# A change to a kernel

A Trainium2 kernel in raw Bass for eight cores. Each change is traced through the code before it is run; then its result is given, and at the end why.

## The inputs

From the reference program:

~~~python
kernel_name = 'mk_prb_d1_jaxref_1024_d5c7aa'
def setup_inputs(seed: int = 0):
    np.random.seed(seed)
    _w = jnp.asarray
    def _L0_attn_setup():
        import jax, jax.numpy as jnp
        import numpy as np
        B, S, D_IN, D_OUT, H = (4, 2048, 1024, 1024, 16)
        HD = D_OUT // H
        key = jax.random.key(seed)
        ks = jax.random.split(key, 6)
        s = 1.0 / np.sqrt(D_IN)
        return {'x': jax.random.normal(ks[0], (B, S, D_IN), dtype=jnp.float32), 'Wq': jax.random.uniform(ks[1], (D_IN, D_OUT), jnp.float32, -s, s), 'Wk': jax.random.uniform(ks[2], (D_IN, D_OUT), jnp.float32, -s, s), 'Wv': jax.random.uniform(ks[3], (D_IN, D_OUT), jnp.float32, -s, s), 'Wo': jax.random.uniform(ks[4], (D_OUT, D_OUT), jnp.float32, -s, s), 'bo': jax.random.uniform(ks[5], (D_OUT,), jnp.float32, -s, s)}
    _L0_attn_in = _L0_attn_setup()
    def _L0_ffn_setup():
        import jax, jax.numpy as jnp
        import numpy as np
        H = 1024
        I = 512
        E = 8
        K = 2
        SI = I * 2
        B, S = (2, 1024)
        def _mlp(x, gw, uw, dw):
            return jax.nn.silu(x @ gw.T) * (x @ uw.T) @ dw.T
        key = jax.random.key(seed)
        ks = jax.random.split(key, 9)
        s = 0.02
        return {'x': jax.random.normal(ks[0], (B, S, H), jnp.float32), 'gate_w': jax.random.normal(ks[1], (E, H), jnp.float32) * s, 'lb_bias': jnp.zeros((E,), jnp.float32), 'expert_gate_w': jax.random.normal(ks[2], (E, I, H), jnp.float32) * s, 'expert_up_w': jax.random.normal(ks[3], (E, I, H), jnp.float32) * s, 'expert_down_w': jax.random.normal(ks[4], (E, H, I), jnp.float32) * s, 'shared_gate_w': jax.random.normal(ks[5], (SI, H), jnp.float32) * s, 'shared_up_w': jax.random.normal(ks[6], (SI, H), jnp.float32) * s, 'shared_down_w': jax.random.normal(ks[7], (H, SI), jnp.float32) * s}
    _L0_ffn_in = _L0_ffn_setup()
    _d = {
        "L0_attn_x": _L0_attn_in["x"],
        "L0_attn_Wq": _L0_attn_in["Wq"],
        "L0_attn_Wk": _L0_attn_in["Wk"],
        "L0_attn_Wv": _L0_attn_in["Wv"],
        "L0_attn_Wo": _L0_attn_in["Wo"],
        "L0_attn_bo": _L0_attn_in["bo"],
        "L0_ffn_gate_w": _L0_ffn_in["gate_w"],
        "L0_ffn_lb_bias": _L0_ffn_in["lb_bias"],
        "L0_ffn_expert_gate_w": _L0_ffn_in["expert_gate_w"],
        "L0_ffn_expert_up_w": _L0_ffn_in["expert_up_w"],
        "L0_ffn_expert_down_w": _L0_ffn_in["expert_down_w"],
        "L0_ffn_shared_gate_w": _L0_ffn_in["shared_gate_w"],
        "L0_ffn_shared_up_w": _L0_ffn_in["shared_up_w"],
        "L0_ffn_shared_down_w": _L0_ffn_in["shared_down_w"],
    }
    _x0 = _d["L0_attn_x"]
    _d["L0_attn_x"] = jax.random.normal(jax.random.fold_in(jax.random.key(seed), 1), (2, 8192, 1024), dtype=_x0.dtype)
    del _x0
    return _d
~~~

## The kernel

This version passes the check below. Parts that the changes do not touch are left out, as marked.

~~~python
import numpy as np
import concourse.bass as bass
import concourse.bacc as bacc
import concourse.mybir as mybir
from concourse.bass_utils import run_bass_kernel_spmd
from contextlib import ExitStack
F32 = mybir.dt.float32
BF16 = mybir.dt.bfloat16
I32 = mybir.dt.int32
U32 = mybir.dt.uint32
AF = mybir.ActivationFunctionType
ALU = mybir.AluOpType
AX = mybir.AxisListType
D = 1024
NH = 16
HD = 64
NE = 8
IE = 512
EXP_SHIFT = 2.0
LN_EPS = 1e-5
def units_of(g):
    units = [[(kt, 0, 0)] for kt in range(16 * g)]
    units.append([(16 * g, 0, 0)])
    for a in range(1, 8):
        units.append([(16 * g + a, 32 * a, 0), (16 * g + 16 - a, 512 - 32 * a, 512 - 32 * a)])
    units.append([(16 * g + 8, 256, 0)])
    return units
class SelfCount:
    def __init__(self, eng, sem):
        self.eng = eng
        self.sem = sem
        self.n = 0
    def inc(self, ins):
        ins.then_inc(self.sem, 1)
        self.n += 1
    def settle(self):
        self.eng.wait_ge(self.sem, self.n)
def build_nc(S=8192):
    T = S // 4
    PFX = S
    NKT = PFX // 128
    NQT = T // 128
    NQB = T // 512
    NCH = S // 512
    NCHO = T // 512
    NT = 2 * S // 128
    NBLK = (2 * T - NE) // 256 + NE
    WE = 24 * IE
    UNITS = [units_of(g) for g in range(NQB)]
    NU = [len(u) for u in UNITS]
    NUH = sum(NU)
    NGRP = 8 * NQB
    nc = bacc.Bacc("TRN2", target_bir_lowering=False,
                   dynamic_dma_scratch_size=16384)
    x_b = nc.dram_tensor("x_b", [NCH, 128, 8 * 512], F32, kind="ExternalInput")
    x_o = nc.dram_tensor("x_o", [NCH, 128, 8 * 512], F32, kind="ExternalInput")
    x_own = nc.dram_tensor("x_own", [T, D], F32, kind="ExternalInput")
    wq = nc.dram_tensor("wq", [128, 8 * D], F32, kind="ExternalInput")
    wk = nc.dram_tensor("wk", [128, 8 * D], F32, kind="ExternalInput")
    wv = nc.dram_tensor("wv", [128, 8 * D], F32, kind="ExternalInput")
    wo = nc.dram_tensor("wo", [128, 8 * D], F32, kind="ExternalInput")
    bo = nc.dram_tensor("bo", [1, D], F32, kind="ExternalInput")
    gwT = nc.dram_tensor("gwT", [128, 8 * NE], F32, kind="ExternalInput")
    lb = nc.dram_tensor("lb", [1, NE], F32, kind="ExternalInput")
    wexp = nc.dram_tensor("wexp", [NE, 128, WE], F32, kind="ExternalInput")
    sgwT = nc.dram_tensor("sgwT", [128, 8 * 2 * IE], F32, kind="ExternalInput")
    suwT = nc.dram_tensor("suwT", [128, 8 * 2 * IE], F32, kind="ExternalInput")
    sdwT = nc.dram_tensor("sdwT", [128, 8 * D], F32, kind="ExternalInput")
    msk = nc.dram_tensor("msk", [128, 32], F32, kind="ExternalInput")
    y = nc.dram_tensor("y", [T, D], F32, kind="ExternalOutput")
    k_spill = nc.dram_tensor("k_spill", [8, 128, PFX], BF16, kind="Internal")
    v_spill = nc.dram_tensor("v_spill", [8, 128, NKT * 128], BF16, kind="Internal")
    wgu_d = nc.dram_tensor("wgu_d", [NE * 128, 16 * IE], BF16, kind="Internal")
    wdn_d = nc.dram_tensor("wdn_d", [NE * 128, 8 * IE], BF16, kind="Internal")
    xs = nc.dram_tensor("xs", [NBLK * 256, D], BF16, kind="Internal")
    ys = nc.dram_tensor("ys", [NBLK * 256, D], F32, kind="Internal")
    xsT_d = nc.dram_tensor("xsT_d", [NBLK, 128, 8 * 256], BF16, kind="Internal")
    r_spill = nc.dram_tensor("r_spill", [T, D], F32, kind="Internal")
    es = ExitStack()
    def sb(st, name, shape, dtype):
        return st.enter_context(nc.sbuf_tensor(name, shape, dtype))
    def ps(st, name, shape, dtype=F32):
        return st.enter_context(nc.psum_tensor(name, shape, dtype))
    def sem(name):
        return es.enter_context(nc.semaphore(name))
    ones_mat = sb(es, "ones_mat", [128, 128], BF16)
    ones_col_f = sb(es, "ones_col_f", [128, 1], F32)
    ones_row_f = sb(es, "ones_row_f", [1, 128], F32)
    ones_blk = sb(es, "ones_blk", [128, 32], BF16)
    sel_f = sb(es, "sel_f", [128, 128], F32)
    msk_sb = sb(es, "msk_sb", [128, 32], BF16)
    ones_row_bf = sb(es, "ones_row_bf", [1, 128], BF16)
    eps_col = sb(es, "eps_col", [128, 1], F32)
    lb_sb = sb(es, "lb_sb", [1, NE], F32)
    m1o = sb(es, "m1o", [128, NQT * NE], BF16)
    m2o = sb(es, "m2o", [128, NQT * NE], BF16)
    rs_o = sb(es, "rs_o", [128, NQT], F32)
    nm_o = sb(es, "nm_o", [128, NQT], F32)
    idx1 = sb(es, "idx1", [128, NQT], U32)
    idx2 = sb(es, "idx2", [128, NQT], U32)
    widx = sb(es, "widx", [128, NBLK], U32)
    coef1 = sb(es, "coef1", [128, NQT], F32)
    coef2 = sb(es, "coef2", [128, NQT], F32)
    ctmp = sb(es, "ctmp", [128, NQT * NE], F32)
    sc_row = sb(es, "sc_row", [1, 16], F32)
    wmean_row = sb(es, "wmean_row", [1, NE], F32)
    xn_own = sb(es, "xn_own", [128, 8 * T], BF16)
    QW = 8 * T + 8 * D
# ... lines 109 to 147 left out
        same = sb(m, "same", [128, NBLK], F32)
        mmo = sb(m, "mmo", [128, NQT * NE], BF16)
        nb8 = sb(m, "nb8", [128, NE], F32)
        cum8 = sb(m, "cum8", [128, NE], F32)
        off8 = sb(m, "off8", [128, NE], F32)
        tnm = sb(m, "tnm", [128, NT], F32)
        tvar = sb(m, "tvar", [128, NT], F32)
        trs = sb(m, "trs", [128, NT], F32)
        tr1 = sb(m, "tr1", [128, NT], F32)
        tr2 = sb(m, "tr2", [128, NT], F32)
        wsum = sb(m, "wsum", [128, 16], F32)
        lgt = xc[0]
        sgt = xc[1]
        m1t = x2[0][:, 0:NT * NE]
        m2t = x2[1][:, 0:NT * NE]
        pos = nm_sb[:, 0:NQT * NE]
        tot = nm_sb[:, NQT * NE:2 * NQT * NE]
        pk = nm_sb[:, 2 * NQT * NE:2 * NQT * NE + 2 * NQT]
        rs_t = nm_sb[:, 288:288 + 4 * NQT]
        nm_t = nm_sb[:, 288 + 4 * NQT:288 + 8 * NQT]
        base = rs_sb[:, 0:(NQT + 1) * NE]
        psSt = ps(m, "psSt", [128, 512])
        psM1 = ps(m, "psM1", [128, 512])
        psM2 = ps(m, "psM2", [128, 512])
        psTt = ps(m, "psTt", [128, 512])
        psK = [ps(m, f"psK{i}", [128, 512]) for i in range(2)]
        psV = [ps(m, f"psV{i}", [128, 512]) for i in range(2)]
    cw = sb(es, "cw", [128, 8 * T + 8 * D], BF16)
    ctxT = cw[:, 0:8 * T]
    wo_sb = cw[:, 8 * T:8 * T + 8 * D]
    with ExitStack() as m:
        l_sb = sb(m, "l_sb", [128, 512], F32)
        rl_sb = sb(m, "rl_sb", [128, 512], F32)
        xf = [sb(m, f"xf{i}", [128, D], F32) for i in range(2)]
        kring, vring = [], []
        for i in range(2):
            kring.append(sb(m, f"kring{i}", [128, PFX], BF16))
            vring.append(sb(m, f"vring{i}", [128, PFX], BF16))
        xt = [wq_sb[:, (5 + i) * 1024:(6 + i) * 1024] for i in range(3)]
        xst = wq_sb[:, 5 * 1024:7 * 1024]
        pt = [wq_sb[:, i * 1024:(i + 1) * 1024] for i in range(5)]
        psO = [ps(m, f"psO{i}", [128, 512]) for i in range(2)]
        psL = [ps(m, f"psL{i}", [128, 512]) for i in range(2)]
        psS = [ps(m, f"psS{i}", [128, 1024]) for i in range(2)]
    with ExitStack() as m:
        wgu = [qw[:, i * 16 * IE:(i + 1) * 16 * IE] for i in range(2)]
        wdn = [qw[:, (32 + 8 * i) * IE:(40 + 8 * i) * IE] for i in range(2)]
        sgw = cw[:, 0:8 * 2 * IE]
        suw = cw[:, 8 * 2 * IE:16 * 2 * IE]
        sdw = cw[:, 16 * 2 * IE:16 * 2 * IE + 8 * D]
        xr = [sb(m, f"xr{i}", [128, D], F32) for i in range(3)]
        xsT = [sb(m, f"xsT{i}", [128, 8 * 256], BF16) for i in range(2)]
        sg_buf = [sb(m, f"sg{i}", [128, 512], BF16) for i in range(2)]
        h_sb = [sb(m, f"h{i}", [128, 4 * 256], BF16) for i in range(2)]
        ysb = [sb(m, f"ysb{i}", [128, D], F32) for i in range(4)]
        hs_sb = [sb(m, f"hs{i}", [128, 8 * 512], BF16) for i in range(2)]
        gat = [sb(m, f"gat{i}", [128, D], F32) for i in range(4)]
        bo_sb = sb(m, "bo_sb", [1, D], BF16)
        xr = xr + gat
        psGx = [ps(m, f"psGx{i}", [128, 512]) for i in range(2)]
        psUx = [ps(m, f"psUx{i}", [128, 512]) for i in range(2)]
        psD = [ps(m, f"psD{i}", [128, 512]) for i in range(2)]
        psY = psD
        psWM = ps(m, "psWM", [128, NE])
    s_const = sem("s_const")
    s_sel = sem("s_sel")
    s_gw = sem("s_gw")
    s_smallw = sem("s_smallw")
    s_cs = sem("s_cs")
    s_csb = sem("s_csb")
    s_x0 = [sem(f"s_x0{i}") for i in range(2)]
    s_xb = [sem(f"s_xb{i}") for i in range(2)]
    s_xr = [sem(f"s_xr{i}") for i in range(2)]
    s_sq = sem("s_sq")
    s_strip = sem("s_strip")
    s_st = sem("s_st")
    s_bc = sem("s_bc")
    s_tt = sem("s_tt")
    s_ttc = sem("s_ttc")
    s_var = sem("s_var")
    s_std = sem("s_std")
    s_nrm = sem("s_nrm")
    s_xn = sem("s_xn")
    s_own = sem("s_own")
    s_wk = sem("s_wk")
    s_wv = sem("s_wv")
    s_wq = sem("s_wq")
    s_kmm = sem("s_kmm")
    s_kev = sem("s_kev")
    s_kst = [sem(f"s_kst{i}") for i in range(2)]
    s_vmm = sem("s_vmm")
    s_vev = sem("s_vev")
    s_vst = [sem(f"s_vst{i}") for i in range(2)]
    s_rvar = sem("s_rvar")
    s_rstd = sem("s_rstd")
    s_lg = sem("s_lg")
    s_sig = sem("s_sig")
    s_rt = sem("s_rt")
    s_ws = sem("s_ws")
    s_sc = sem("s_sc")
    s_wmean = sem("s_wmean")
    s_mm = sem("s_mm")
    s_disp = sem("s_disp")
    s_mmo = sem("s_mmo")
    s_cum = sem("s_cum")
    s_cumc = sem("s_cumc")
    s_idx = sem("s_idx")
    s_xf = [sem(f"s_xf{i}") for i in range(2)]
    s_xt = sem("s_xt")
    s_scat = [sem(f"s_scat{i}") for i in range(3)]
    s_zero = sem("s_zero")
    s_xst = sem("s_xst")
    s_xsd = sem("s_xsd")
    s_wbf = sem("s_wbf")
    s_ring = [sem(f"s_ring{i}") for i in range(2)]
    s_smm = sem("s_smm")
    s_exp = sem("s_exp")
    s_msk = sem("s_msk")
    s_pav = sem("s_pav")
    s_grp = sem("s_grp")
    s_lc = sem("s_lc")
    s_lb = sem("s_lb")
    s_rl = sem("s_rl")
    s_ctx = sem("s_ctx")
    s_xl = [sem(f"s_xl{i}") for i in range(7)]
    s_xst3 = [sem(f"s_xst3{i}") for i in range(7)]
    s_wo = sem("s_wo")
    s_bo = sem("s_bo")
    s_o = sem("s_o")
    s_r = sem("s_r")
    s_wmb = sem("s_wmb")
    s_coef = sem("s_coef")
    s_wgu = [sem(f"s_wgu{i}") for i in range(2)]
    s_wdn = [sem(f"s_wdn{i}") for i in range(2)]
    s_xsT = [sem(f"s_xsT{i}") for i in range(2)]
    s_gu = sem("s_gu")
    s_silu = sem("s_silu")
    s_h = sem("s_h")
    s_d = sem("s_d")
    s_ya = sem("s_ya")
    s_yv = sem("s_yv")
    s_yst = [sem(f"s_yst{i}") for i in range(4)]
    s_shw = sem("s_shw")
    s_shd = sem("s_shd")
    s_gat = [sem(f"s_gat{i}") for i in range(2)]
    s_c1 = sem("s_c1")
    s_c2 = sem("s_c2")
    NEV = (NBLK + 1) // 2
    def block_of(b):
        return b // 2 + NEV * (b % 2)
# ... lines 298 to 300 left out
    def beside(b):
        at, of = max(b - 4, 0), NBLK - 4
        return pieces[len(pieces) * at // of:len(pieces) * (at + 1) // of] if b >= 4 else []
    def slot(k):
        return k % 7 if k < NQT else (k - NQT) % 3
    def used(k):
        return sum(1 for i in range(k + 1) if slot(i) == slot(k))
# ... lines 308 to 319 left out
    def at_of(idx):
        ci = idx // 2
        if idx % 2 == 0:
            return max(2 * ci - 1, 0)
        return min(2 * ci + 2, 2 * NCH - 1)
    def own_loads(ci):
        return 16 * (ci // 2 + ci % 2)
    def unit0(q):
        return (q // NQB) * NUH + sum(NU[:q % NQB])
    def masked0(q, u):
        return 9 * q + u - (NU[q % NQB] - 9)
    def pool_program(g):
        def load_x(ci):
            g.dma_start(out=xch[ci % 2][:, :],
                        in_=bass.AP(x_b, ci * 128 * 4096, [[4096, 128], [1, 4096]])
                        ).then_inc(s_xb[ci % 2], 16)
        def load_r(ci):
            g.dma_start(out=xoth[ci % 2],
                        in_=bass.AP(x_o, ci * 128 * 4096, [[4096, 128], [1, 4096]])
                        ).then_inc(s_xr[ci % 2], 16)
        def load_half(dst, src, half, signal):
            g.dma_start(out=dst[:, half * 4096:(half + 1) * 4096],
                        in_=bass.AP(src, half * 4096, [[8 * D, 128], [1, 4096]])
                        ).then_inc(signal, 16)
        g.dma_start(out=gw_sb[:, :], in_=gwT[:, :]).then_inc(s_gw, 16)
# ... lines 345 to 396 left out
            if ci + 2 < NCH:
                g.wait_ge(s_strip, at_of(2 * ci) + 1)
                load_x(ci + 2)
                g.wait_ge(s_strip, at_of(2 * ci + 1) + 1)
                load_r(ci + 2)
            else:
                g.wait_ge(s_strip, at_of(2 * ci + 1) + 1)
                load_half(wq_sb, wq, ci % 2, s_wq)
        g.wait_ge(s_vev, 8 * NCH)
        g.wait_ge(s_idx, 3)
        g.wait_ge(s_kst[0], 16 * NCH)
        g.wait_ge(s_kst[1], 16 * NCH)
        g.wait_ge(s_vst[0], 16 * NCH)
        g.wait_ge(s_vst[1], 16 * NCH)
        load_half(wo_sb, wo, 0, s_wo)
        load_half(wo_sb, wo, 1, s_wo)
        g.wait_ge(s_zero, 16 * (NCH - 1))
        def scatter(tt):
            g.wait_ge(s_xt, tt + 1)
            for idx in (idx1, idx2):
                g.indirect_dma_start(
                    out=xs[:, :], out_offset=bass.IndirectOffsetOnAxis(ap=idx[:, tt:tt + 1], axis=0),
                    in_=xt[tt % 3], in_offset=None).then_inc(s_scat[tt % 3], 16)
        def round_weights(half):
            row = half * 64
            g.dma_start(out=bass.AP(wgu_d, row * 16 * IE, [[16 * IE, 64], [2048, 4], [1, 2048]]),
                        in_=bass.AP(wexp, row * WE, [[WE, 64], [2048, 4], [1, 2048]])
                        ).then_inc(s_wbf, 16)
            g.dma_start(out=bass.AP(wdn_d, row * 8 * IE, [[8 * IE, 64], [2048, 2], [1, 2048]]),
                        in_=bass.AP(wexp, row * WE + 16 * IE, [[WE, 64], [2048, 2], [1, 2048]])
                        ).then_inc(s_wbf, 16)
        for q in range(NGRP):
            for u in range(NU[q % NQB] - 9, NU[q % NQB]):
                n = unit0(q) + u
                at = 8 * T + (n % 5) * 1024
                g.wait_ge(s_exp, n + 1)
                unit = UNITS[q % NQB][u]
                if len(unit) == 1:
                    own = bass.AP(qw, at, [[QW, 128], [512, 2], [1, 32]])
                    by = bass.AP(msk_sb, 0, [[32, 128], [0, 2], [1, 32]])
                else:
                    own = bass.AP(qw, at, [[QW, 128], [512, 2], [unit[1][2], 2], [1, 32]])
                    by = bass.AP(msk_sb, 0, [[32, 128], [0, 2], [0, 2], [1, 32]])
                g.tensor_tensor(own, own, by, ALU.mult).then_inc(s_msk, 1)
            if 2 <= q < NQT + 2:
                scatter(q - 2)
            if q < 2 * NE:
                round_weights(q)
        g.wait_ge(s_pav, 8 * NUH)
        g.wait_ge(s_ctx, NGRP)
        g.dma_start(out=bo_sb[:, :], in_=bo[:, :]).then_inc(s_bo, 16)
        def load_gate_up(b):
            s = block_of(b)
            if b >= 2:
                g.wait_ge(s_gu, gu_at[("r", b - 2, 1)] + 1)
            g.indirect_dma_start(
                out=wgu[b % 2], out_offset=None, in_=wgu_d[:, :],
                in_offset=bass.IndirectOffsetOnAxis(ap=widx[:, s:s + 1], axis=0),
                bounds_check=NE * 128 - 1, oob_is_err=False).then_inc(s_wgu[b % 2], 16)
        def load_down(b):
            s = block_of(b)
            if b >= 2:
                g.wait_ge(s_d, 2 * d_at[("r", b - 2, 1)] + 2)
            g.indirect_dma_start(
                out=wdn[b % 2], out_offset=None, in_=wdn_d[:, :],
                in_offset=bass.IndirectOffsetOnAxis(ap=widx[:, s:s + 1], axis=0),
                bounds_check=NE * 128 - 1, oob_is_err=False).then_inc(s_wdn[b % 2], 16)
        g.wait_ge(s_wbf, 16 * 4 * NE)
        g.wait_ge(s_xsd, 16 * NBLK)
        for b in range(2):
            load_gate_up(b)
            load_down(b)
        g.wait_ge(s_o, 2 * NQT)
        for dst, src in ((sgw, sgwT), (suw, suwT), (sdw, sdwT)):
            g.dma_start(out=dst, in_=src[:, :]).then_inc(s_shw, 16)
        load_gate_up(2)
        for b in range(2, NBLK):
            if b + 1 < NBLK:
                load_gate_up(b + 1)
            load_down(b)
        for i in range(4):
            g.wait_ge(s_yst[i], 16 * len(range(i, 2 * NBLK, 4)))
        for i in range(3, 7):
            g.wait_ge(s_xst3[i], 16 * len(range(i, NQT, 7)))
        for tt in range(NQT):
            if tt >= 2:
                g.wait_ge(s_c1, tt - 1)
                g.wait_ge(s_c2, tt - 1)
            for k, idx in enumerate((idx1, idx2)):
                g.indirect_dma_start(
                    out=gat[2 * (tt % 2) + k][:, :], out_offset=None, in_=ys[:, :],
                    in_offset=bass.IndirectOffsetOnAxis(ap=idx[:, tt:tt + 1], axis=0)
                    ).then_inc(s_gat[tt % 2], 16)
    def pe_program(t):
        def strips(idx):
            ci, other = idx // 2, idx % 2
            n = at_of(idx)
            src = xoth[ci % 2] if other else xch[ci % 2]
            def sums(half):
                for dc in range(4 * half, 4 * half + 4):
                    at = 32 * (dc % 4)
                    t.matmul(psSt[at:at + 32, :], stat_w[:, dc * 32:(dc + 1) * 32],
                             src[:, dc * 512:(dc + 1) * 512], start=(dc < 4), stop=False,
                             tile_position=(0, at), skip_group_check=True)
            def sums_of_squares(half):
                t.wait_ge(s_sq, 2 * n + half + 1)
                for dc in range(4 * half, 4 * half + 4):
                    at = 32 * (dc % 4)
                    ins = t.matmul(psSt[at:at + 32, :], sq_w[:, :],
                                   x2[half][:, (dc % 4) * 512:(dc % 4 + 1) * 512],
                                   start=False, stop=(half == 1),
                                   tile_position=(0, at), skip_group_check=True)
                return ins
            if idx == 0:
# ... lines 511 to 525 left out
        def broadcast(ci):
            t.wait_ge(s_st, at_of(2 * ci) + 1)
            if ci:
                t.wait_ge(s_var, ci)
            t.matmul(psM1[:, :], sel_m[:, :], st_sb[:, :],
                     start=True, stop=True).then_inc(s_bc, 1)
            t.matmul(psM2[:, :], sel_q[:, :], st_sb[:, :],
                     start=True, stop=True).then_inc(s_bc, 1)
        def by_token(idx):
            n = at_of(idx)
            t.wait_ge(s_st, n + 1)
            if n:
                t.wait_ge(s_ttc, n)
            for j in range(4):
                ins = t.matmul(psTt[:, 10 * j:10 * j + 10], st_sb[:, 128 * j:128 * j + 128],
                               sel10[:, :], start=True, stop=True)
            ins.then_inc(s_tt, 1)
        def first_k_blocks():
            for p in range(4):
                t.wait_ge(s_xn, p + 1)
                for hp in range(2):
                    for dc in (2 * p, 2 * p + 1):
                        ins = t.matmul(psK[hp][:, :],
                                       wk_sb[:, dc * D + hp * 128: dc * D + hp * 128 + 128],
                                       xnp[0][:, dc * 512:(dc + 1) * 512],
                                       start=(dc == 0), stop=(dc == 7))
                    if p == 3:
                        ins.then_inc(s_kmm, 1)
        def k_block(ci, hp):
            n = ci * 8 + hp
            if n >= 2:
                t.wait_ge(s_kev, n - 1)
            for dc in range(8):
                ins = t.matmul(psK[n % 2][:, :],
                               wk_sb[:, dc * D + hp * 128: dc * D + hp * 128 + 128],
                               xnp[ci % 2][:, dc * 512:(dc + 1) * 512],
                               start=(dc == 0), stop=(dc == 7))
            ins.then_inc(s_kmm, 1)
        def v_block(ci, j):
            gi, jt = j // 4, j % 4
            n = ci * 8 + j
            if n >= 2:
                t.wait_ge(s_vev, n - 1)
            for dc in range(8):
                ins = t.matmul(psV[n % 2][:, :],
                               xnp[ci % 2][:, dc * 512 + jt * 128: dc * 512 + jt * 128 + 128],
                               wv_sb[:, dc * D + gi * 512: dc * D + gi * 512 + 512],
                               start=(dc == 0), stop=(dc == 7))
            ins.then_inc(s_vmm, 1)
# ... lines 575 to 614 left out
        def dispatch_counts():
            t.wait_ge(s_ws, 2)
            t.matmul(psM2[0:1, 0:16], ones_col_f[:, :], wsum[:, :],
                     start=True, stop=True).then_inc(s_sc, 1)
            t.wait_ge(s_mmo, 1)
            t.matmul(psTt[:, 0:NQT * NE], tri[:, :], mmo[:, :], start=True, stop=True)
            t.matmul(psM1[:, 0:NQT * NE], ones_mat[:, :], mmo[:, :],
                     start=True, stop=True).then_inc(s_cum, 1)
# ... lines 623 to 655 left out
        def context(q, u):
# ... lines 657 to 664 left out
            if u == 0 and q >= 2:
                t.wait_ge(s_ctx, q - 1)
            for kt, q0, c0 in UNITS[g][u]:
                for h in range(2):
# ... lines 669 to 673 left out
        def row_sums(q, u, strip):
            g = q % NQB
            n = unit0(q) + u
            for kt, q0, c0 in UNITS[g][u]:
                for h in range(2):
                    at = 32 * (strip + h)
                    ins = t.matmul(psL[q % 2][at:at + 32, q0:512], ones_blk[:, :],
                                   pt[n % 5][:, h * 512 + c0: h * 512 + c0 + 512 - q0],
                                   start=(u == strip // 2), stop=False, tile_position=(0, at),
                                   skip_group_check=True)
            return ins
        def close(q):
            g = q % NQB
            rows = 64 if g == 0 else 128
            t.wait_ge(s_lc, q + 1)
            t.matmul(psL[q % 2][:, :], sel_f[0:rows, :], l_sb[0:rows, :],
                     start=True, stop=True, skip_group_check=True).then_inc(s_lb, 1)
        order = [(q, u) for q in range(NGRP) for u in range(NU[q % NQB])]
        for n in range(len(order) + 5):
            if n < len(order):
# ... lines 694 to 702 left out
            else:
                for m in (n - 4, n - 3):
                    if 0 <= m < len(order):
                        q, u = order[m]
                        row_sums(q, u, 2 * (u % 2) if q % NQB else 0).then_inc(s_pav, 1)
                        if u == NU[q % NQB] - 1:
                            t.drain().then_inc(s_grp, 1)
                        if q >= 1 and u == 4:
                            close(q - 1)
        close(NGRP - 1)
        t.wait_ge(s_ctx, NGRP)
        t.wait_ge(s_wo, 32)
        for tt in range(NQT):
            for hc in range(2):
# ... lines 717 to 724 left out
                if n == 0:
                    t.wait_ge(s_bo, 16)
                t.matmul(psY[hc][:, :], ones_row_bf[:, :],
                         bo_sb[:, hc * 512: hc * 512 + 512], start=False,
                         stop=True).then_inc(s_o, 1)
        t.wait_ge(s_wmean, 4)
        t.matmul(psWM[:, :], ones_row_f[:, :], wmean_row[:, :],
                 start=True, stop=True).then_inc(s_wmb, 1)
        def gate_up(b):
# ... lines 734 to 736 left out
            for pair in range(2):
                n = gu_at[("r", b, pair)]
                if n >= 2:
                    t.wait_ge(s_silu, n - 1)
                    t.wait_ge(s_h, n - 1)
                for dst, at in ((psGx[n % 2], 0), (psUx[n % 2], 8 * IE)):
                    for half in range(2):
                        ic = 2 * pair + half
                        for dc in range(8):
                            col = at + dc * IE + ic * 128
                            ins = t.matmul(dst[:, half * 256:half * 256 + 256],
                                           wgu[w][:, col:col + 128],
                                           xsT[w][:, dc * 256:(dc + 1) * 256],
                                           start=(dc == 0), stop=(dc == 7))
                ins.then_inc(s_gu, 1)
        def down_free(d, hc):
            if d == 0:
                t.wait_ge(s_r, 2 * NQT)
            elif d_order[d - 1][0] == "r":
                before = sum(1 for item in d_order[:d] if item[0] == "r")
                if hc == 0:
                    t.wait_ge(s_ya, before)
                else:
                    t.wait_ge(s_yv, before)
            else:
                before = sum(1 for item in d_order[:d] if item[0] == "s")
                t.wait_ge(s_shd, 2 * (before - 1) + hc + 1)
# ... lines 764 to 776 left out
        def shared_gate_up(tb, ic):
            n = gu_at[("s", tb, ic)]
            t.wait_ge(s_silu, n - 1)
            t.wait_ge(s_h, n - 1)
            for dst, w in ((psGx[n % 2], sgw), (psUx[n % 2], suw)):
                for dc in range(8):
                    ins = t.matmul(dst[:, :],
                                   w[:, dc * 2 * IE + ic * 128: dc * 2 * IE + ic * 128 + 128],
                                   xn_own[:, dc * T + tb * 512: dc * T + tb * 512 + 512],
                                   start=(dc == 0), stop=(dc == 7))
            ins.then_inc(s_gu, 1)
        def shared_down(tb, j):
            t.wait_ge(s_h, gu_at[("s", tb, 7)] + 1)
            for hc in range(2):
                down_free(d_at[("s", tb, j)], hc)
                for ic in range(8):
                    ins = t.matmul(psD[hc][:, :],
                                   hs_sb[tb % 2][:, ic * 512 + j * 128: ic * 512 + j * 128 + 128],
                                   sdw[:, ic * D + hc * 512: ic * D + hc * 512 + 512],
                                   start=(ic == 0), stop=(ic == 7))
                ins.then_inc(s_d, 1)
        gate_up(0)
        for b in range(NBLK):
            if b + 1 < NBLK:
                gate_up(b + 1)
            for kind, tb, i in beside(b):
                if tb == 0 and kind == "gu":
                    t.wait_ge(s_shw, 48)
                if kind == "gu":
                    shared_gate_up(tb, i)
# ... lines 807 to 815 left out
    def act_program(a):
        def squares(idx, half):
            ci, other = idx // 2, idx % 2
            n = at_of(idx)
            if idx == 0:
                a.wait_ge(s_x0[half], 16)
            elif half == 0:
                if other:
                    a.wait_ge(s_xr[ci % 2], 16 * (ci // 2 + 1))
                else:
                    a.wait_ge(s_xb[ci % 2], own_loads(ci))
                a.wait_ge(s_strip, n)
            src = xoth[ci % 2] if other else xch[ci % 2]
            a.activation(x2[half][:, :], src[:, half * 2048:(half + 1) * 2048],
                         AF.Square).then_inc(s_sq, 1)
        def strip_copy(idx):
            n = at_of(idx)
            a.wait_ge(s_strip, n + 1)
            if n:
                a.wait_ge(s_tt, n)
            a.copy(st_sb[:, :], psSt[:, :]).then_inc(s_st, 1)
        def deviation(ci):
            a.wait_ge(s_var, ci + 1)
            a.activation(var_sb[:, :], var_sb[:, :], AF.Sqrt,
                         bias=eps_col[:, :]).then_inc(s_std, 1)
        def k_copy(ci, hp):
            n = ci * 8 + hp
            a.wait_ge(s_kmm, n + 1)
            if hp % 4 == 0 and ci:
                a.wait_ge(s_kst[hp // 4], 16 * ci)
            a.copy(kev[hp // 4][:, (hp % 4) * 512:(hp % 4) * 512 + 512],
                   psK[n % 2][:, :]).then_inc(s_kev, 1)
        def v_copy(ci, j):
            gi, jt = j // 4, j % 4
            n = ci * 8 + j
            a.wait_ge(s_vmm, n + 1)
            if jt == 0 and ci:
                a.wait_ge(s_vst[gi], 16 * ci)
            a.copy(bass.AP(vev[gi], jt * 128, [[2048, 128], [512, 4], [1, 128]]),
                   bass.AP(psV[n % 2], 0, [[512, 128], [128, 4], [1, 128]])
                   ).then_inc(s_vev, 1)
# ... lines 857 to 898 left out
        for n in range(8 * NCHO):
            hp, tc = n // NCHO, n % NCHO
            a.wait_ge(s_kmm, NCH * 8 + n + 1)
            a.copy(q_sb[:, hp * T + tc * 512: hp * T + tc * 512 + 512],
                   psK[n % 2][:, :]).then_inc(s_kev, 1)
        for q in range(NGRP):
            for u, unit in enumerate(UNITS[q % NQB]):
                n = unit0(q) + u
                wide = 512 - unit[0][1] if len(unit) == 1 else 512
                a.wait_ge(s_smm, n + 1)
                if n >= 5:
                    a.wait_ge(s_pav, n - 4)
                a.activation(bass.AP(qw, 8 * T + (n % 5) * 1024, [[QW, 128], [512, 2], [1, wide]]),
                             bass.AP(psS[n % 2], 0, [[1024, 128], [512, 2], [1, wide]]),
                             AF.Exp, scale=0.125, bias=-EXP_SHIFT).then_inc(s_exp, 1)
        def silu(n):
            gb = n % 2
            a.wait_ge(s_gu, n + 1)
            if n >= 2:
                a.wait_ge(s_h, n - 1)
            a.activation(sg_buf[gb][:, :], psGx[gb][:, :], AF.Silu).then_inc(s_silu, 1)
        def left_half(b, j):
            n = 2 * b + j
            a.wait_ge(s_d, 2 * d_at[("r", b, j)] + 1)
            if n >= 4:
                a.wait_ge(s_yst[n % 4], 16 * (n // 4))
            a.copy(ysb[n % 4][:, 0:512], psD[0][:, :]).then_inc(s_ya, 1)
# ... lines 926 to 938 left out
    def dve_program(v):
# ... lines 940 to 957 left out
        def token_copy(idx):
            v.wait_ge(s_tt, at_of(idx) + 1)
            v.tensor_copy(stt[:, idx * 40:idx * 40 + 40], psTt[:, 0:40]).then_inc(s_ttc, 1)
# ... lines 961 to 994 left out
        def col(k):
            return bass.AP(stt, k, [[NT * 10, 128], [10, NT]])
        def by_expert(tile):
            return bass.AP(tile, 0, [[NT, 128], [1, NT], [0, NE]])
        def grid(tile):
            return tile[:, 0:NT * NE].rearrange("p (t e) -> p t e", e=NE)
        def one_row(tile):
            return bass.AP(tile, 0, [[NE, 128], [0, NT], [1, NE]])
# ... lines 1003 to 1023 left out
        def first_of(mask):
            rt.inc(v.tensor_tensor(grid(lgt), grid(mask), one_row(desc8), ALU.mult))
            rt.settle()
            rt.inc(v.reduce_max(trd[:, :], grid(lgt), axis=AX.X))
            rt.settle()
            rt.inc(v.tensor_tensor(grid(mask), grid(lgt), by_expert(trd), ALU.is_equal))
            rt.settle()
# ... lines 1031 to 1045 left out
        first_of(m2t)
        for stat, dst in ((trs, rs_t), (tnm, nm_t)):
            rt.inc(v.tensor_copy(dst.rearrange("p (j t) -> p j t", j=4),
                                 bass.AP(stat, 0, [[NT, 128], [1, 4], [8, NQT]])))
        rt.settle()
# ... lines 1051 to 1073 left out
        dp.inc(v.tensor_scalar(lt64[:, :], lt64[:, :], 0.0, None, ALU.is_lt))
        v.wait_ge(s_mm, 256)
        v.tensor_tensor(mmo[:, :], m1o[:, :], m2o[:, :], ALU.add).then_inc(s_mmo, 1)
        dp.inc(v.memset(base[:, 0:NE], 0.0))
# ... lines 1078 to 1081 left out
        for tt in range(NQT):
# ... lines 1083 to 1137 left out
        v.tensor_tensor(wmean_row[:, :], sc_row[:, 0:8], sc_row[:, 8:16],
                        ALU.mult).then_inc(s_wmean, 1)
        for q in range(NGRP):
            hp, g = q // NQB, q % NQB
            rows = 64 if g == 0 else 128
            v.wait_ge(s_grp, q + 1)
            if q:
                v.wait_ge(s_lb, q)
            v.tensor_copy(l_sb[0:rows, :], psL[q % 2][0:rows, :]).then_inc(s_lc, 1)
            v.wait_ge(s_lb, q + 1)
            if q:
                v.wait_ge(s_ctx, q)
            v.reciprocal(rl_sb[:, :], psL[q % 2][:, :]).then_inc(s_rl, 1)
            v.wait_ge(s_rl, q + 1)
            v.tensor_tensor(ctxT[:, hp * T + g * 512: hp * T + g * 512 + 512],
                            psO[q % 2][:, :], rl_sb[:, :], ALU.mult).then_inc(s_ctx, 1)
            if 1 <= q <= NQT:
                tt = q - 1
                v.wait_ge(s_xf[tt % 2], 16 * (tt // 2 + 1))
                v.wait_ge(s_mm, 256)
                if tt >= 3:
                    v.wait_ge(s_scat[tt % 3], 32 * (tt // 3))
                v.tensor_scalar(xt[tt % 3], xf[tt % 2][:, :], rs_o[:, tt:tt + 1],
                                nm_o[:, tt:tt + 1], ALU.mult, ALU.add).then_inc(s_xt, 1)
        for n in range(NQT * 2):
            tt, hc = n // 2, n % 2
            if hc == 0:
                v.wait_ge(s_xl[slot(tt)], 16 * used(tt))
            v.wait_ge(s_o, n + 1)
            half = xr[slot(tt)][:, hc * 512:hc * 512 + 512]
            v.tensor_tensor(half, psY[hc][:, :], half, ALU.add).then_inc(s_r, 1)
        v.wait_ge(s_wmb, 1)
        tokens = ctmp.ap().rearrange("p (t e) -> p t e", e=NE)
        for k, (mask, coef) in enumerate(((m1o, coef1), (m2o, coef2))):
# ... lines 1172 to 1177 left out
            v.reduce_sum(coef[:, :], tokens, axis=AX.X).then_inc(s_coef, 1)
        def hidden(n, dst):
            v.wait_ge(s_silu, n + 1)
            v.tensor_tensor(dst, psUx[n % 2][:, :], sg_buf[n % 2][:, :],
                            ALU.mult).then_inc(s_h, 1)
        def expert_hidden(b):
            for pair in range(2):
                if b >= 2 and pair == 0:
                    v.wait_ge(s_d, 2 * d_at[("r", b - 2, 1)] + 2)
                hidden(gu_at[("r", b, pair)], h_sb[b % 2][:, pair * 512:pair * 512 + 512])
        def right_half(b, j):
            n = 2 * b + j
            v.wait_ge(s_d, 2 * d_at[("r", b, j)] + 2)
            if n >= 4:
                v.wait_ge(s_yst[n % 4], 16 * (n // 4))
            v.tensor_copy(ysb[n % 4][:, 512:1024], psD[1][:, :]).then_inc(s_yv, 1)
        def shared_hidden(tb, ic):
            if tb >= 2 and ic == 0:
                v.wait_ge(s_d, 2 * d_at[("s", tb - 2, 3)] + 2)
            hidden(gu_at[("s", tb, ic)], hs_sb[tb % 2][:, ic * 512:(ic + 1) * 512])
        def shared_add(tb, j):
            tt = tb * 4 + j
            k = NQT + tt
            v.wait_ge(s_xl[slot(k)], 16 * used(k))
            for hc in range(2):
                v.wait_ge(s_d, 2 * d_at[("s", tb, j)] + hc + 1)
                half = xr[slot(k)][:, hc * 512:hc * 512 + 512]
                v.tensor_tensor(half, psD[hc][:, :], half, ALU.add).then_inc(s_shd, 1)
# ... lines 1206 to 1216 left out
        HT = NQT // 2
        def choices(tt):
            k = NQT + HT + tt
            v.wait_ge(s_gat[tt % 2], 32 * (tt // 2 + 1))
            v.wait_ge(s_xl[slot(k)], 16 * used(k))
            v.scalar_tensor_tensor(xr[slot(k)][:, :], gat[2 * (tt % 2)][:, :], coef1[:, tt:tt + 1],
                                   xr[slot(k)][:, :], ALU.mult, ALU.add).then_inc(s_c1, 1)
            v.wait_ge(s_c1, tt + 1)
            v.scalar_tensor_tensor(xr[slot(k)][:, :], gat[2 * (tt % 2) + 1][:, :],
                                   coef2[:, tt:tt + 1],
                                   xr[slot(k)][:, :], ALU.mult, ALU.add).then_inc(s_c2, 1)
# ... lines 1228 to 1233 left out
        for tt in range(HT, NQT):
# ... lines 1235 to 1241 left out
    def sp_program(sy):
# ... lines 1243 to 1255 left out
                             ).then_inc(s_kst[half], 16)
            for half in range(2):
                sy.wait_ge(s_vev, 8 * ci + 4 * half + 4)
                sy.dma_start(out=bass.AP(v_spill, half * 4 * 128 * PFX + ci * 512,
                                         [[PFX, 128], [128 * PFX, 4], [1, 512]]),
                             in_=vev[half].ap().rearrange("p (h w) -> p h w", h=4)
                             ).then_inc(s_vst[half], 16)
        sy.wait_ge(s_ws, 1)
        for j in range(4):
            for mask, dst in ((x2[0], m1o), (x2[1], m2o)):
                sy.dma_start(out=dst[32 * j:32 * j + 32, :].rearrange("p (t e) -> p t e", e=NE),
                             in_=bass.AP(mask, j * NE, [[2048, 32], [8 * NE, NQT], [1, NE]])
                             ).then_inc(s_mm, 16)
            for stat, dst in ((rs_t, rs_o), (nm_t, nm_o)):
                sy.dma_start(out=dst[32 * j:32 * j + 32, :],
                             in_=stat[0:32, j * NQT:(j + 1) * NQT]).then_inc(s_mm, 16)
        for half in range(2):
            sy.wait_ge(s_kst[half], 16 * NCH)
            sy.wait_ge(s_vst[half], 16 * NCH)
        sy.wait_ge(s_own, NCH)
        sy.wait_ge(s_ws, 2)
        def load_pair(hp):
            rb = hp % 2
            if hp >= 2:
                sy.wait_ge(s_pav, NUH * (hp - 1))
            sy.dma_start(out=kring[rb][:, :],
                         in_=bass.AP(k_spill, hp * 128 * PFX, [[PFX, 128], [1, PFX]])
                         ).then_inc(s_ring[rb], 16)
            sy.dma_start(out=vring[rb][:, :],
                         in_=bass.AP(v_spill, hp * 128 * PFX, [[PFX, 128], [1, PFX]])
                         ).then_inc(s_ring[rb], 16)
        load_pair(0)
        sy.wait_ge(s_mm, 256)
        for tt in range(2):
            sy.dma_start(out=xf[tt][:, :], in_=x_own[tt * 128:(tt + 1) * 128, :]
                         ).then_inc(s_xf[tt], 16)
        sy.wait_ge(s_sc, 1)
        sy.wait_ge(s_idx, 3)
        sy.wait_ge(s_wmean, 1)
        load_pair(1)
        for tt in range(2, NQT):
            sy.wait_ge(s_xt, tt - 1)
            sy.dma_start(out=xf[tt % 2][:, :], in_=x_own[tt * 128:(tt + 1) * 128, :]
                         ).then_inc(s_xf[tt % 2], 16)
            if tt % NQB == NQB - 1:
                load_pair(tt // NQB + 2)
        for i in range(3):
            sy.wait_ge(s_scat[i], 32 * len(range(i, NQT, 3)))
        for b in range(NBLK):
            if b:
                sy.wait_ge(s_xsd, 16 * b)
            sy.dma_start(out=xst.rearrange("p (c t) -> p c t", c=8),
                         in_=xs[b * 256:(b + 1) * 256, :], transpose=True).then_inc(s_xst, 16)
            sy.wait_ge(s_xst, 16 * (b + 1))
            sy.dma_start(out=bass.AP(xsT_d, b * 128 * 2048, [[2048, 128], [1, 2048]]),
                         in_=xst).then_inc(s_xsd, 16)
            if b == NBLK // 4:
                load_pair(6)
            if b == 5 * NBLK // 8:
                load_pair(7)
        sy.wait_ge(s_pav, 8 * NUH)
        sy.wait_ge(s_ctx, NGRP)
        def tile_from(k):
            i = slot(k)
            if used(k) > 1:
                sy.wait_ge(s_xst3[i], 16 * (used(k) - 1))
            if k < NQT:
                src = x_own[k * 128:(k + 1) * 128, :]
            else:
                if k < NQT + HT:
                    tt, last = k - NQT, k - NQT
                else:
                    tt = k - NQT - HT
                    last = NQT + tt if tt < HT else tt
                sy.wait_ge(s_xst3[slot(last)], 16 * used(last))
                src = r_spill[tt * 128:(tt + 1) * 128, :]
            sy.dma_start(out=xr[i][:, :], in_=src).then_inc(s_xl[i], 16)
        HT = NQT // 2
        for k in range(7):
            tile_from(k)
        sy.wait_ge(s_xsd, 16 * NBLK)
        def load_inputs(b):
            w = b % 2
            if b >= 2:
                sy.wait_ge(s_gu, gu_at[("r", b - 2, 1)] + 1)
            sy.dma_start(out=xsT[w][:, :],
                         in_=bass.AP(xsT_d, block_of(b) * 128 * 2048, [[2048, 128], [1, 2048]])
                         ).then_inc(s_xsT[w], 16)
        load_inputs(0)
        load_inputs(1)
        for tt in range(NQT):
            sy.wait_ge(s_r, 2 * (tt + 1))
            sy.dma_start(out=r_spill[tt * 128:(tt + 1) * 128, :], in_=xr[slot(tt)][:, :]
                         ).then_inc(s_xst3[slot(tt)], 16)
            if tt + 7 < NQT:
                tile_from(tt + 7)
        def store_shared(tt):
            k = NQT + tt
            sy.wait_ge(s_shd, 2 * (tt + 1))
            sy.dma_start(out=r_spill[tt * 128:(tt + 1) * 128, :], in_=xr[slot(k)][:, :]
                         ).then_inc(s_xst3[slot(k)], 16)
            tile_from(k + 3)
        def store_outputs(b):
            for n in (2 * b, 2 * b + 1):
                sy.wait_ge(s_ya, n + 1)
                sy.wait_ge(s_yv, n + 1)
                row = block_of(b) * 256 + (n % 2) * 128
                sy.dma_start(out=ys[row:row + 128, :], in_=ysb[n % 4][:, :]
                             ).then_inc(s_yst[n % 4], 16)
        for b in range(NBLK):
            if b + 2 < NBLK:
                load_inputs(b + 2)
            if b == 4:
                for k in range(NQT, NQT + 3):
                    tile_from(k)
            for kind, tb, i in beside(b):
                if kind == "d":
                    store_shared(tb * 4 + i)
            store_outputs(b)
        for tt in range(NQT):
            k = NQT + HT + tt
            if tt < HT:
                sy.wait_ge(s_c2, tt + 1)
            else:
                sy.wait_ge(s_shd, 2 * (tt + 1))
            sy.dma_start(out=y[tt * 128:(tt + 1) * 128, :], in_=xr[slot(k)][:, :]
                         ).then_inc(s_xst3[slot(k)], 16)
            if tt + 3 < NQT:
                tile_from(k + 3)
        for k in range(2 * NQT + HT - 3, 2 * NQT + HT):
            sy.wait_ge(s_xst3[slot(k)], 16 * used(k))
    with es, nc.Block() as block:
        @block.tensor
        def _(t):
            pe_program(t)
        @block.vector
        def _(v):
            dve_program(v)
        @block.scalar
        def _(s):
            act_program(s)
        @block.gpsimd
        def _(g):
            pool_program(g)
        @block.sync
        def _(sy):
            sp_program(sy)
    nc.compile()
    return nc
def own_rows(p, S):
    return (np.arange(S // 128)[:, None] * 128 + 32 * p + np.arange(32)[None, :]).reshape(-1)
def make_in_maps(inputs):
    x = np.asarray(inputs["L0_attn_x"], np.float32)
    B, S, _ = x.shape
# ... lines 1410 to 1416 left out
    def by_part(w):
        w = np.asarray(w, np.float32)
        return np.ascontiguousarray(w.reshape(8, 128, -1).transpose(1, 0, 2).reshape(128, -1))
    def by_chunk(xt):
        return np.ascontiguousarray(
            xt.reshape(-1, 512, 8, 128).transpose(0, 3, 2, 1).reshape(-1, 128, 8 * 512))
    sgwT = by_part(np.asarray(inputs["L0_ffn_shared_gate_w"]).T)
    suwT = by_part(np.asarray(inputs["L0_ffn_shared_up_w"]).T)
    sdwT = by_part(np.asarray(inputs["L0_ffn_shared_down_w"]).T)
    shared = {
        "wq": by_part(inputs["L0_attn_Wq"]),
        "wk": by_part(inputs["L0_attn_Wk"]),
        "wv": by_part(inputs["L0_attn_Wv"]),
        "wo": by_part(inputs["L0_attn_Wo"]),
        "bo": np.asarray(inputs["L0_attn_bo"], np.float32).reshape(1, D),
        "gwT": by_part(gw.T),
        "lb": np.asarray(inputs["L0_ffn_lb_bias"], np.float32).reshape(1, NE),
        "wexp": wexp, "sgwT": sgwT, "suwT": suwT, "sdwT": sdwT,
    }
    maps = []
    for c in range(8):
# ... lines 1438 to 1441 left out
        m = dict(shared)
        m["x_own"] = np.ascontiguousarray(x[b, own_rows(p, S)])
        m["x_b"] = by_chunk(x[b, order.reshape(-1)])
        m["x_o"] = by_chunk(x[1 - b])
# ... lines 1446 to 1448 left out
def kernel(**inputs):
    x = np.asarray(inputs["L0_attn_x"])
    B, S, _ = x.shape
    nc = build_nc(S)
    in_maps = make_in_maps(inputs)
    res = run_bass_kernel_spmd(nc, in_maps, core_ids=list(range(8)))
    out = np.zeros((2, S, D), np.float32)
    for c in range(8):
        out[c // 4, own_rows(c % 4, S)] = res.results[c]["y"]
    return out
~~~

## The check

Each version is built for the chip and then run in the instruction-level simulator with its race detector on. The run must end, and the outputs must be finite and agree with the reference within bounds. A version can fail by a data race, a semaphore race, a deadlock, NaN or inf, wrong values, a read of memory that it has not written, or a refusal by the build. The simulator fills memory that was never written with NaN and refuses most reads of bytes that still belong to an earlier tile.

## Change 1, to the kernel above

~~~diff
--- before.py
+++ after.py
@@ -72,6 +72,7 @@
     v_spill = nc.dram_tensor("v_spill", [8, 128, NKT * 128], BF16, kind="Internal")
     wgu_d = nc.dram_tensor("wgu_d", [NE * 128, 16 * IE], BF16, kind="Internal")
     wdn_d = nc.dram_tensor("wdn_d", [NE * 128, 8 * IE], BF16, kind="Internal")
+    wsh_d = nc.dram_tensor("wsh_d", [3, 128, 8 * D], BF16, kind="Internal")
     xs = nc.dram_tensor("xs", [NBLK * 256, D], BF16, kind="Internal")
     ys = nc.dram_tensor("ys", [NBLK * 256, D], F32, kind="Internal")
     xsT_d = nc.dram_tensor("xsT_d", [NBLK, 128, 8 * 256], BF16, kind="Internal")
@@ -176,13 +177,13 @@
     ctxT = cw[:, 0:8 * T]
     wo_sb = cw[:, 8 * T:8 * T + 8 * D]
     with ExitStack() as m:
-        l_sb = sb(m, "l_sb", [128, 512], F32)
-        rl_sb = sb(m, "rl_sb", [128, 512], F32)
-        xf = [sb(m, f"xf{i}", [128, D], F32) for i in range(2)]
         kring, vring = [], []
         for i in range(2):
             kring.append(sb(m, f"kring{i}", [128, PFX], BF16))
             vring.append(sb(m, f"vring{i}", [128, PFX], BF16))
+        l_sb = sb(m, "l_sb", [128, 512], F32)
+        rl_sb = sb(m, "rl_sb", [128, 512], F32)
+        xf = [sb(m, f"xf{i}", [128, D], F32) for i in range(2)]
         xt = [wq_sb[:, (5 + i) * 1024:(6 + i) * 1024] for i in range(3)]
         xst = wq_sb[:, 5 * 1024:7 * 1024]
         pt = [wq_sb[:, i * 1024:(i + 1) * 1024] for i in range(5)]
@@ -196,13 +197,13 @@
         suw = cw[:, 8 * 2 * IE:16 * 2 * IE]
         sdw = cw[:, 16 * 2 * IE:16 * 2 * IE + 8 * D]
         xr = [sb(m, f"xr{i}", [128, D], F32) for i in range(3)]
+        gat = [sb(m, f"gat{i}", [128, D], F32) for i in range(4)]
+        bo_sb = sb(m, "bo_sb", [1, D], BF16)
         xsT = [sb(m, f"xsT{i}", [128, 8 * 256], BF16) for i in range(2)]
         sg_buf = [sb(m, f"sg{i}", [128, 512], BF16) for i in range(2)]
         h_sb = [sb(m, f"h{i}", [128, 4 * 256], BF16) for i in range(2)]
         ysb = [sb(m, f"ysb{i}", [128, D], F32) for i in range(4)]
         hs_sb = [sb(m, f"hs{i}", [128, 8 * 512], BF16) for i in range(2)]
-        gat = [sb(m, f"gat{i}", [128, D], F32) for i in range(4)]
-        bo_sb = sb(m, "bo_sb", [1, D], BF16)
         xr = xr + gat
         psGx = [ps(m, f"psGx{i}", [128, 512]) for i in range(2)]
         psUx = [ps(m, f"psUx{i}", [128, 512]) for i in range(2)]
@@ -259,6 +260,7 @@
     s_xst = sem("s_xst")
     s_xsd = sem("s_xsd")
     s_wbf = sem("s_wbf")
+    s_wsh = sem("s_wsh")
     s_ring = [sem(f"s_ring{i}") for i in range(2)]
     s_smm = sem("s_smm")
     s_exp = sem("s_exp")
@@ -425,6 +427,13 @@
             g.dma_start(out=bass.AP(wdn_d, row * 8 * IE, [[8 * IE, 64], [2048, 2], [1, 2048]]),
                         in_=bass.AP(wexp, row * WE + 16 * IE, [[WE, 64], [2048, 2], [1, 2048]])
                         ).then_inc(s_wbf, 16)
+        def round_shared(k):
+            src = (sgwT, suwT, sdwT)[k // 2]
+            at = k % 2 * 64 * 8 * D
+            g.dma_start(out=bass.AP(wsh_d, (k // 2) * 128 * 8 * D + at,
+                                    [[8 * D, 64], [2048, 4], [1, 2048]]),
+                        in_=bass.AP(src, at, [[8 * D, 64], [2048, 4], [1, 2048]])
+                        ).then_inc(s_wsh, 16)
         for q in range(NGRP):
             for u in range(NU[q % NQB] - 9, NU[q % NQB]):
                 n = unit0(q) + u
@@ -442,9 +451,12 @@
                 scatter(q - 2)
             if q < 2 * NE:
                 round_weights(q)
+            elif q < 2 * NE + 6:
+                round_shared(q - 2 * NE)
+            if q == NGRP - 3:
+                g.wait_ge(s_pav, 7 * NUH)
+                g.dma_start(out=bo_sb[:, :], in_=bo[:, :]).then_inc(s_bo, 16)
         g.wait_ge(s_pav, 8 * NUH)
-        g.wait_ge(s_ctx, NGRP)
-        g.dma_start(out=bo_sb[:, :], in_=bo[:, :]).then_inc(s_bo, 16)
         def load_gate_up(b):
             s = block_of(b)
             if b >= 2:
@@ -466,9 +478,6 @@
         for b in range(2):
             load_gate_up(b)
             load_down(b)
-        g.wait_ge(s_o, 2 * NQT)
-        for dst, src in ((sgw, sgwT), (suw, suwT), (sdw, sdwT)):
-            g.dma_start(out=dst, in_=src[:, :]).then_inc(s_shw, 16)
         load_gate_up(2)
         for b in range(2, NBLK):
             if b + 1 < NBLK:
@@ -1284,15 +1293,15 @@
             sy.dma_start(out=vring[rb][:, :],
                          in_=bass.AP(v_spill, hp * 128 * PFX, [[PFX, 128], [1, PFX]])
                          ).then_inc(s_ring[rb], 16)
+        sy.wait_ge(s_mm, 256)
         load_pair(0)
-        sy.wait_ge(s_mm, 256)
-        for tt in range(2):
-            sy.dma_start(out=xf[tt][:, :], in_=x_own[tt * 128:(tt + 1) * 128, :]
-                         ).then_inc(s_xf[tt], 16)
         sy.wait_ge(s_sc, 1)
         sy.wait_ge(s_idx, 3)
         sy.wait_ge(s_wmean, 1)
         load_pair(1)
+        for tt in range(2):
+            sy.dma_start(out=xf[tt][:, :], in_=x_own[tt * 128:(tt + 1) * 128, :]
+                         ).then_inc(s_xf[tt], 16)
         for tt in range(2, NQT):
             sy.wait_ge(s_xt, tt - 1)
             sy.dma_start(out=xf[tt % 2][:, :], in_=x_own[tt * 128:(tt + 1) * 128, :]
@@ -1313,8 +1322,7 @@
                 load_pair(6)
             if b == 5 * NBLK // 8:
                 load_pair(7)
-        sy.wait_ge(s_pav, 8 * NUH)
-        sy.wait_ge(s_ctx, NGRP)
+        sy.wait_ge(s_pav, 7 * NUH)
         def tile_from(k):
             i = slot(k)
             if used(k) > 1:
@@ -1333,6 +1341,8 @@
         HT = NQT // 2
         for k in range(7):
             tile_from(k)
+        sy.wait_ge(s_pav, 8 * NUH)
+        sy.wait_ge(s_ctx, NGRP)
         sy.wait_ge(s_xsd, 16 * NBLK)
         def load_inputs(b):
             w = b % 2
@@ -1365,6 +1375,13 @@
         for b in range(NBLK):
             if b + 2 < NBLK:
                 load_inputs(b + 2)
+            if b == 0:
+                sy.wait_ge(s_o, 2 * NQT)
+                sy.wait_ge(s_wsh, 96)
+            if b < 3:
+                sy.dma_start(out=(sgw, suw, sdw)[b],
+                             in_=bass.AP(wsh_d, b * 128 * 8 * D, [[8 * D, 128], [1, 8 * D]])
+                             ).then_inc(s_shw, 16)
             if b == 4:
                 for k in range(NQT, NQT + 3):
                     tile_from(k)
~~~

### Trace

1. The diff in order, with S = 8192: T = 2048, NQT = 16, NQB = 4, NCH = 16, NBLK = 23, NU = 9, 25, 41, 57, NUH = 132, NGRP = 32.
 - New DRAM `wsh_d` [3, 128, 8192] BF16.
 - Attention scope: the rings come first, then `l_sb`, `rl_sb`, `xf`.
 - Expert scope: `gat` and `bo_sb` move up behind `xr`.
 - New semaphore `s_wsh`; new Pool function `round_shared`, called for q = 16..21.
 - `bo_sb` load moves to q = 29 behind `s_pav` 7*NUH; Pool loses `s_ctx`.
 - Pool loses the `s_o` wait and the three shared weight loads.
 - SP: `s_mm` now precedes `load_pair(0)`; the `xf` loads follow `load_pair(1)`.
 - SP: the first seven `tile_from` run after 7*NUH; the 8*NUH and `s_ctx` waits follow them.
 - SP: loads of `sgw`, `suw`, `sdw` from `wsh_d` at b = 0, 1, 2.

2. Layout, counted from the end of `cw`, in KiB. Attention: `kring0` 0–16, `vring0` 16–32, `kring1` 32–48, `vring1` 48–64, `l_sb` 64–66, `rl_sb` 66–68, `xf` 68–76. Experts: `xr` 0–12, `gat` 12–28, `bo_sb` 28–30, `xsT` 30–38, `sg` 38–40, `h` 40–44, `ysb` 44–60, `hs` 60–76. Both scopes total 76 KiB, as before, so space does not grow.

3. `wsh_d`: who writes it before SP reads? For k = 0..5 the source is `sgwT, suwT, sdwT` at k//2, and `at` is 0 or 64*8192. k = 5 starts at 2*128*8192 + 64*8192 and covers 64 rows of 4*2048, ending exactly at 3*128*8192. Each source has 8*1024 columns (`8 * 2 * IE` or `8 * D`), so the reads fit. F32 to BF16 is a cast; the Trainium skill ties casting DMA to the GpSimd queue, and this one is issued there. q = 16..21 lie below 32, so six DMAs give 96. SP waits `s_wsh` 96, the full total, so no partial count can pass it.

4. Early `bo_sb`, on 28–30 KiB, inside `vring0`. Pair 6 is the last user of ring 0. Is 7*NUH the end of pair 6? `row_sums(...).then_inc(s_pav, 1)` counts one per unit; pairs 0..6 make 924. The context lines are partly left out, yet `load_pair` overwrites a ring on NUH*(hp-1), and the exp reuses `pt` on `s_pav` n-4, so the count already stands for finished PE reads. The write of pair 6 reached PE through its ring, then PE through `s_pav`, then Pool. At q = 29 Pool has already passed `s_exp` 958, which needed `s_pav` 953, so the wait cannot block. PE's `s_bo` 16 before the bias product is unchanged.

5. Early tiles: k = 0..6 write `xr`+`gat`, 0–28 KiB, all within ring 0. SP has passed `load_pair(7)` (issued at b = 14), which targets ring 1 at 32–64. Pair 7 reads only 32–64, and DVE works on 64–68. `used(k)` is 1 for these, so no further wait arises. `xsT` at 30–38 crosses into `kring1`; `load_inputs(0)` sits after 8*NUH and `s_ctx` 32. The hidden, silu and store buffers are written only after PE gate-ups or later, and PE waits `s_ctx` NGRP first. `l_sb` and `rl_sb` under `hs` are finished by the same chain.

6. Removed Pool waits: `s_ctx` NGRP and `s_o` 32. What does Pool then write? `load_gate_up(0..1)` and `load_down(0..1)` fill all of `qw`: 16384 columns over `q_sb`, 8192 over `wq_sb`. Readers there are PE scores and `pt` (finished at `s_pav` 1056), scatters from `xt` (SP waits `s_scat` before the transposes) and `xst` (Pool waits `s_xsd` 368). DVE's `xt` writes precede `s_xt`. The late context multiplication touches `psO`, `rl_sb` and `cw`, none of them Pool targets. `load_gate_up(2)` still waits `s_gu`. The final gathers into `gat` keep their `s_yst`, `s_xst3` waits. Nothing relied on the lost waits.

7. Shared weights by SP: `sgw`, `suw`, `sdw` cover all 24576 columns of `cw`, over `ctxT` and `wo_sb`. At b = 0 SP waits `s_o` 32, after the last projection product; the writers of `ctxT` and `wo_sb` reached PE by `s_ctx` and `s_wo`. Both sides are BF16 with 128 rows, legal on SP. Three DMAs give `s_shw` 48, the total PE waits for.

8. Could that new wait lock up? SP has already passed `s_r` 32, which implies `s_o` 32. At b = 0 `load_inputs(2)` waits gate-up 0, which PE reaches with inputs 0 and 1 loaded. `store_outputs(0)` and (1) let b = 2 come; `beside(b)` is empty below 4, so PE needs `s_shw` only at b = 4, by which time inputs 2, 3 and 4 have been supplied. `s_wsh` depends only on Pool's group loop. No cycle.

9. SP start. `s_mm` 256 is 16 DMAs already issued by SP, so it is met. `xf` now waits for `s_sc`, `s_idx`, `s_wmean`; DVE signals these before its group loop and reads `xf` only at q = 1, so no lock.

10. What of the phase-one bytes under the moved rings? Previously pair 0 lay at 12–44 before `s_mm`, and `xf` at 4–12 after it. Now pair 0 covers 0–32 after `s_mm`. So 4–32 is written under at least the old conditions. 0–4 was `l_sb`/`rl_sb`, first written by DVE after `s_grp` 1; it is now written before `s_idx` 3. Which phase-one buffer lies there? The allocations in lines 109–147 are left out. The late dispatch buffers printed (`same`, `mmo`, `cum8`, `wsum`) come last in that scope, behind the large ones, while these bytes are 48–52 KiB from its start. The printed lines show no late reader there, but do not place `rs_sb` or `nm_sb`.

11. The other moved ranges: `kring1` and `vring1`, 32–64, load after `s_idx` 3 and `s_wmean`, no earlier than what was written there before. `xf` at 68–76 comes after the same waits as the old `vring1`. `l_sb` and `rl_sb` at 64–68 are written after `s_grp`, which follows SP's spill waits through `s_ring`, and PE's own order. These are covered.

12. Weighing: no certain fault was found. The riskiest visible access is the tile and bias loads over ring 0 during pair 7, closed by `sy.wait_ge(s_pav, 7 * NUH)` and its Pool twin. The residue is the first 4 KiB of `kring0` against unseen phase-one buffers, a possible data race. The forecast is a pass.

Verdict before the run: it passes the check (chance of passing: 83 in 100).

### Result

The version passed the check. It also gave the right result on a Trainium2 chip.

## Why change 1 passed

A near version failed with a data race:

~~~text
RaceCondition: Single-core race (core 0)
WRITE(xf0) without proper synchronization with prior op WRITE(mmo) which is DVE instruction #278, but this WRITE is only synchronized with DVE instructions through #275. The current op is SDMA packets on HWDGE queue of SP (qSPDynamicHW) engines 0,1,2,3,4,5,6,7,8,9,10,11,12,13,14,15 (#97 on engine 0).
Prior Instruction I-17637 : DVE TensorTensor wait:S[s_mm]>=256 out=[dt.bfloat16@mmo_set:[[128, 128], [1, 128]]] in=[dt.bfloat16@m1o_set:[[128, 128], [1, 128]], dt.bfloat16@m2o_set:[[128, 128], [1, 128]]] op=AluOpType.add  update:S[s_mmo]++1
[cut]
~~~

From that version to this one:

~~~diff
--- before.py
+++ after.py
@@ -1296,11 +1296,11 @@
         sy.wait_ge(s_mm, 256)
         load_pair(0)
-        for tt in range(2):
-            sy.dma_start(out=xf[tt][:, :], in_=x_own[tt * 128:(tt + 1) * 128, :]
-                         ).then_inc(s_xf[tt], 16)
         sy.wait_ge(s_sc, 1)
         sy.wait_ge(s_idx, 3)
         sy.wait_ge(s_wmean, 1)
         load_pair(1)
+        for tt in range(2):
+            sy.dma_start(out=xf[tt][:, :], in_=x_own[tt * 128:(tt + 1) * 128, :]
+                         ).then_inc(s_xf[tt], 16)
         for tt in range(2, NQT):
             sy.wait_ge(s_xt, tt - 1)
~~~

The risky place is the new position of `xf`. With the rings first, `xf` lies at 68–76 KiB of the attention scope instead of 4–12, on bytes that the earlier scope used for late dispatch buffers.

The near version shows it. There the `xf` loads stood directly after `sy.wait_ge(s_mm, 256)` and `load_pair(0)`. DVE's `v.tensor_tensor(mmo[:, :], m1o[:, :], m2o[:, :], ALU.add)` waits for the same `s_mm` 256, so one count released both. The message names the pair: WRITE(xf0) against WRITE(mmo), DVE #278, with the load ordered only through #275.

The version here issues the loads after the waits on `s_sc`, `s_idx` and `s_wmean`. The `wmean_row` product, the one printed raise of `s_wmean`, stands after the `mmo` add in DVE's program; but PE waits for `s_wmean` at 4, so the first raise, which meets `sy.wait_ge(s_wmean, 1)`, need not be this product and may lie in left-out lines. That the three waits together put the add before the load is shown by the pass; the printed part of the path is PE's `t.wait_ge(s_mmo, 1)` before the products that raise `s_cum`, from which `s_idx` likely follows. The order of PE's reads of `mmo` runs likely through `s_cum` and `s_idx`, partly in left-out lines.

The passing kernel had `vring1` at 60–76 KiB, written by `load_pair(1)` behind those same waits, while its `xf` at 4–12 was loaded behind `s_mm` and ahead of them. The rule, that a DMA's write over reused bytes needs a wait covering another engine's last use of them, comes from the code and the message.

The trace in hindsight. The forecast was right. Step 11 decided it: "`xf` at 68–76 comes after the same waits as the old `vring1`", which was at 60–76 KiB. It did not name `mmo` as the tenant there.

Step 9 is false in two details. "DVE signals these" does not hold for `s_sc`, which PE's `psM2` product in `dispatch_counts` raises. "reads `xf` only at q = 1" should be q = 1 to 16; q = 1 is the first read. Its finding of no lock stands.

Step 10's doubt about the first 4 KiB under `kring0`, and steps 4, 5 and 11 on left-out context and allocation lines, rested on unseen code. The simulator pass settles that no race was reported there; the chip run gave the right result.

To carry over. When a layout swap moves a DMA target onto other bytes of an ended scope, check that the loading queue waits for the last use of the buffers now beneath it, not merely for the wait that sufficed at the old address.
